# A change to a kernel

A Trainium2 kernel in raw Bass. Each change is traced through the code before it is run; then its result is given, and at the end why.

## The inputs

From the reference program:

~~~python
kernel_name = 'mk_hybrid_d1_jaxref_r8_e1bbb4'
~~~

The reference program's inputs, by name, type and shape:

~~~text
L0_attn_a_x: float32 [4, 512, 128]
L0_attn_a_Wq: float32 [128, 128]
L0_attn_a_bq: float32 [128]
L0_attn_a_Wk: float32 [128, 128]
L0_attn_a_bk: float32 [128]
L0_attn_a_Wv: float32 [128, 128]
L0_attn_a_bv: float32 [128]
L0_attn_a_Wo: float32 [128, 128]
L0_attn_a_bo: float32 [128]
L0_attn_b_Wqkv_w: float32 [3072, 128]
L0_attn_b_Wqkv_b: float32 [3072]
L0_attn_b_Wo_w: float32 [128, 1024]
L0_attn_b_Wo_b: float32 [128]
L0_attn_b_ghost: float32 [16]
L0_ffn_W_r: float32 [128, 128]
L0_ffn_W_k: float32 [128, 128]
L0_ffn_W_v: float32 [128, 128]
L0_ffn_mu_r: float32 [128]
L0_ffn_mu_k: float32 [128]
~~~

## The kernel

This version passes the check below. Parts that the changes do not touch are left out, as marked.

~~~python
from contextlib import ExitStack
import concourse.bass as bass
from concourse import mybir
F32 = mybir.dt.float32
F32R = mybir.dt.float32r
BF16 = mybir.dt.bfloat16
ALU = mybir.AluOpType
ACT = mybir.ActivationFunctionType
AX_X = mybir.AxisListType.X
P = 128
B = 4
S = 512
TILES = S // P
EPS = 1e-5
HEADS = 16
HD_A = P // HEADS
GROUP = 4
GROUPS = HEADS // GROUP
BLK = GROUP * HD_A
SCALE_A = HD_A ** -0.5
M_ROWS = 3 * BLK
HD_B = 64
PAIRS = HEADS // 2
SCALE_B = HD_B ** -0.5
CAUSAL = TILES * (TILES + 1) // 2 * P
ROW_AT = [P * i * (i + 1) // 2 for i in range(TILES + 1)]
COL_AT = [sum((TILES - k) * P for k in range(n)) for n in range(TILES + 1)]
UNITS = [(0,), (1,), (2, 3)]
def nth(b, per, n):
    count = b * per + n
    return max(count, 0) if isinstance(b, int) else count
def each_batch(engine, batch):
    batch(0, False, True, True)
    with engine.Fori(1, B - 1) as b:
        batch(b, True, True, True)
    batch(B - 1, True, True, False)
    batch(B, True, False, False)
class Chip:
    def __init__(self, nc, ctx):
        self.nc, self.ctx = nc, ctx
    def sb(self, name, shape, dt=F32):
        return self.ctx.enter_context(self.nc.sbuf_tensor(name, shape, dt))
    def sems(self, *names):
        return [self.ctx.enter_context(self.nc.semaphore(n)) for n in names]
def memory(c):
    c.ps = c.ctx.enter_context(c.nc.psum_tensor("ps", [P, 8, 512], F32))
# ... lines 47 to 136 left out
def setup(c, d):
# ... lines 138 to 142 left out
    with c.nc.Block() as block:
# ... lines 144 to 154 left out
        def _(act):
            for dst, src in ((c.ident[:], d["ident"]), (c.bka[:], d["bka"]), (c.head_mask[:], d["head_mask"]),
                             (c.bqa[:], d["bqa"]), (c.bva[:], d["bva"].partition_broadcast(P))):
                act.dma_start(dst, src).then_inc(c.first_loaded, 16)
            act.dma_start(c.boa[:], d["boa"].partition_broadcast(P)).then_inc(c.boa_loaded, 16)
            act.dma_start(c.woa[:], d["woa"]).then_inc(c.woa_loaded, 16)
            act.wait_ge(c.first_loaded, 6 * 16)
        @block.vector
        def _(dve):
            n = 0
# ... lines 165 to 227 left out
def ln_pool(c, pool, l, b):
    k = l * B + b
    pool.wait_ge(c.ln_mean, nth(k, TILES, TILES))
    pool.tensor_tensor(c.var_eps[:], c.mean_var[:, :, 1], c.eps[:], ALU.add).then_inc(c.ln_eps, 1)
    pool.wait_ge(c.ln_eps, k + 1)
    pool.wait_ge(c.ln_xn, nth(k, TILES, 0))
    pool.tensor_tensor(c.rstd[:], c.var_eps[:], c.minus_half[:], ALU.pow).then_inc(c.ln_rstd, 1)
def ln_tensor(c, pe, l, b, bank):
    k = l * B + b
    for t in range(TILES):
        pe.wait_ge(c.ln_xn, nth(k, TILES, t + 1))
        mm = pe.transpose(c.ps[:, bank, t * P:(t + 1) * P], c.xn[:, t, :], c.ident[:])
    mm.then_inc(c.ln_turned, 1)
def three_passes(pe, out, lhs, rhs):
    (lh, ll), (rh, rl) = lhs, rhs
    pe.matmul(out, lh, rh, start=True, stop=False)
    pe.matmul(out, ll, rh, start=False, stop=False)
    return pe.matmul(out, lh, rl, start=False, stop=True)
def add_bias(c, pool, l, b, bias):
    pool.wait_ge(c.ln_xn, nth(l * B + b, TILES, TILES))
    x_b = c.x_res[:, bass.ds(b * TILES, TILES), :]
    pool.tensor_tensor(x_b, x_b, bias[:].rearrange("p (a d) -> p a d", a=1).broadcast_to([P, TILES, P]),
                       ALU.add).then_inc(c.x_bias, 1)
class Mixing:
    def __init__(self, c, f):
# ... lines 253 to 259 left out
        self.dx, self.xr, self.xk, self.gated, self.relu_k, self.k_act, self.tanh_r = \
            [flat[:, n:n + S] for n in at]
    def norm_and_value(self, pe, b, prev=True, own=True):
        c, ps, k = self.c, self.c.ps, self.f * B + b
        if own:
            pe.wait_ge(c.r_tanh, k)
            ln_tensor(c, pe, self.l, b, 0)
        if prev:
            pe.wait_ge(c.kact_ok, k)
            for t in range(TILES):
                mm = pe.matmul(ps[:, 1, t * P:(t + 1) * P], self.k_act[:, t * P:(t + 1) * P], c.wv[:],
                               start=True, stop=True)
            mm.then_inc(c.v_ps, 1)
    def key_and_receptance(self, pe, b):
        c, ps, k = self.c, self.c.ps, self.f * B + b
        pe.wait_ge(c.gated_ok, k)
        pe.wait_ge(c.xk_ok, k + 1)
        pe.matmul(ps[:, 1, :], c.wk[:], self.xk, start=True, stop=True).then_inc(c.k_ps, 1)
        pe.wait_ge(c.xr_ok, k + 1)
        pe.wait_ge(c.xt_ok, k + 1)
        for t in range(TILES):
            mm = pe.matmul(ps[:, 0, t * P:(t + 1) * P], self.xr[:, t * P:(t + 1) * P], c.wr[:],
                           start=True, stop=True)
        mm.then_inc(c.r_ps, 1)
    def statistics(self, dve, b):
        if self.f == 0:
            dve.wait_ge(self.c.a_added, b + 1)
        else:
            dve.wait_ge(self.c.b_added, TILES * (b + 1))
        ln_statistics(self.c, dve, self.l, b)
    def vector(self, dve, b, prev=True, own=True, more=True):
        c, ps, k = self.c, self.c.ps, self.f * B + b
        xt, dx, gated = c.xt, self.dx, self.gated
        if own:
            ln_normalise(c, dve, self.l, b)
        if more:
            self.statistics(dve, b + 1)
        if own:
            dve.wait_ge(c.xt_ok, k + 1)
            dve.wait_ge(c.xr_ok, k)
            dve.tensor_tensor(dx, xt[:, 1:S + 1], xt[:, 0:S], ALU.subtract).then_inc(c.dx_ok, 1)
        if prev:
            dve.wait_ge(c.r_tanh, k)
            dve.wait_ge(c.v_ps, k)
            dve.wait_ge(c.f_added, k - 1)
            dve.scalar_tensor_tensor(out=gated, in0=self.tanh_r, scalar=1.0, in1=ps[:, 1, :],
                                     op0=ALU.add, op1=ALU.mult).then_inc(c.gated_ok, 1)
        if own:
            dve.wait_ge(c.dx_ok, k + 1)
            dve.wait_ge(c.k_ps, k)
            dve.scalar_tensor_tensor(out=self.xk, in0=dx, scalar=c.mu[:, 1:2], in1=xt[:, 0:S],
                                     op0=ALU.mult, op1=ALU.add).then_inc(c.xk_ok, 1)
            dve.wait_ge(c.r_ps, k)
            dve.scalar_tensor_tensor(out=self.xr, in0=dx, scalar=c.mu[:, 0:1], in1=xt[:, 0:S],
                                     op0=ALU.mult, op1=ALU.add).then_inc(c.xr_ok, 1)
        if prev:
            dve.wait_ge(c.gated_ok, k)
            x_b = c.x_res[:, (b - 1) * TILES:b * TILES, :]
            dve.scalar_tensor_tensor(out=x_b, in0=gated.rearrange("p (t d) -> p t d", t=TILES),
                                     scalar=0.5, in1=x_b, op0=ALU.mult, op1=ALU.add).then_inc(c.f_added, 1)
    def keep_input(self, act, b):
        c, ps, k = self.c, self.c.ps, self.f * B + b
        act.wait_ge(c.ln_turned, self.l * B + b + 1)
        act.wait_ge(c.xr_ok, k)
        act.activation(c.xt[:, 1:S + 1], ps[:, 0, :], ACT.Copy).then_inc(c.xt_ok, 1)
    def activations(self, act, b):
        c, ps, k = self.c, self.c.ps, self.f * B + b
        act.wait_ge(c.k_ps, k + 1)
        act.wait_ge(c.kact_ok, k)
        act.activation(self.relu_k, ps[:, 1, :], ACT.Relu).then_inc(c.k_relu, 1)
        act.wait_ge(c.k_relu, k + 1)
        act.wait_ge(c.v_ps, k)
        act.activation(self.k_act, self.relu_k, ACT.Square).then_inc(c.kact_ok, 1)
        act.wait_ge(c.r_ps, k + 1)
        act.wait_ge(c.gated_ok, k)
        act.activation(self.tanh_r, ps[:, 0, :], ACT.Tanh, scale=0.5).then_inc(c.r_tanh, 1)
    def pool(self, pool, b):
        ln_pool(self.c, pool, self.l, b)
# ... lines 338 to 342 left out
def last_mixing(c, f, out):
    mix, last = Mixing(c, f), B - 1
    with c.nc.Block() as block:
        @block.tensor
        def _(pe):
            mix.norm_and_value(pe, last)
            mix.key_and_receptance(pe, last)
            mix.norm_and_value(pe, B, own=False)
        @block.vector
        def _(dve):
            mix.statistics(dve, last)
            mix.vector(dve, last, more=False)
            mix.vector(dve, B, own=False, more=False)
        @block.scalar
        def _(act):
            mix.keep_input(act, last)
            mix.activations(act, last)
        @block.gpsimd
        def _(pool):
            mix.pool(pool, last)
        @block.sync
        def _(sp):
            mix.store(sp, out, (B - 2, B - 1))
            sp.wait_ge(c.out_stored, B * 16)
def attention_a(c, d):
    nc, ps = c.nc, c.ps
    MAXIMA = HEADS * TILES
    HALVES = HEADS * 2
    def k_stack(g, j):
        return c.stack[:, GROUP * (g % 2) + j, :]
    def q_stack(g):
        return c.q_stack[:, g % GROUPS, :]
    def probs(g, j):
        return c.probs[:, GROUP * (g % 2) + j, :]
    mix = Mixing(c, 0)
    VALUES_AT = (5, 8, 12, 15)
    NORM_AT = ((0, 5), (0, 14), (1, 9))
    KEY_AT = ((0, 9), (1, 2), (2, 9))
    with nc.Block() as block:
        @block.tensor
        def _(pe):
            def project_k(b, g):
                three_passes(pe, ps[:, 7, :], (c.wka_hi[:, g % GROUPS, :], c.wka_lo[:, g % GROUPS, :]), (c.xn_hi[:], c.xn_lo[:]))\
                    .then_inc(c.ka_ps, 1)
            def project_q(b, g):
                pe.wait_ge(c.ka_lo, nth(b, GROUPS, g + 1))
                three_passes(pe, ps[:, 7, :], (c.wqa_hi[:, g % GROUPS, :], c.wqa_lo[:, g % GROUPS, :]), (c.xn_hi[:], c.xn_lo[:]))\
                    .then_inc(c.qa_ps, 1)
            def project_values(b):
                pe.wait_ge(c.qa_lo, nth(b, GROUPS, 3))
                for t in range(TILES):
                    tok = slice(t * P, (t + 1) * P)
                    mm = three_passes(pe, ps[:, 7, tok], (c.xn_hi[:, tok], c.xn_lo[:, tok]),
                                      (c.wva_hi[:], c.wva_lo[:]))
                mm.then_inc(c.va_ps, 1)
            def scores(b, g, i):
                j, qt = divmod(i, TILES)
                n = 16 * g + i
                if i == 0:
                    pe.wait_ge(c.qa_lo, nth(b, GROUPS, g + 1))
                if qt == 0 and j == 0:
                    pe.wait_ge(c.km_dve, nth(b, GROUPS, g + 1))
                elif qt == 0:
                    pe.wait_ge(c.km_act, nth(b, HEADS - GROUPS, (GROUP - 1) * g + j))
                pe.wait_ge(c.n_max, nth(b, MAXIMA, n - 1))
                pe.matmul(ps[:, n % 2, :], q_stack(g)[:, qt * P:(qt + 1) * P], k_stack(g, j),
                          start=True, stop=True).then_inc(c.n_ps, 1)
            def turn_maxima(b, g):
                pe.wait_ge(c.m_lo, nth(b, GROUPS, g + 1))
# ... lines 412 to 415 left out
            def scores_turned(b, g, i):
# ... lines 417 to 422 left out
                mm = pe.matmul(ps[:, 2 + 2 * (half % 2) + kt % 2, :], k_stack(g, j)[:, kt * P:(kt + 1) * P],
                               q_stack(g), start=True, stop=True)
                if kt % 2 == 1:
                    mm.then_inc(c.t_ps, 1)
            def times_values(b, g, kt):
                if kt == 0:
                    pe.wait_ge(c.va_ok, nth(b, 1, 1 if g >= 0 else 0))
                    pe.wait_ge(c.t_exp, nth(b, HALVES, 8 * g + 8))
                    pe.wait_ge(c.oa_sb, nth(b, GROUPS, g))
                for j in range(GROUP):
                    mm = pe.matmul(ps[BLK * j:BLK * (j + 1), 6, :], c.v_a[:, kt, (GROUP * g + j) % HEADS, :],
                                   probs(g, j)[:, kt * S:(kt + 1) * S], start=(kt == 0), stop=(kt == TILES - 1))
                if kt == TILES - 1:
                    mm.then_inc(c.oa_ps, 1)
# ... lines 437 to 441 left out
            def turn_batch(b):
# ... lines 443 to 445 left out
                mm.then_inc(c.at_turned, 1)
            def output_product(b):
                pe.wait_ge(c.at_sb, nth(b, 1, 0))
                for t in range(TILES):
                    mm = pe.matmul(ps[:, 7, t * P:(t + 1) * P], c.a_chan[:, t * P:(t + 1) * P], c.woa[:],
                                   start=True, stop=True)
                mm.then_inc(c.woa_ps, 1)
            def step(b, s, prev, own, more):
                if prev if s == 0 else own:
                    maxima_at = 2 if s == 3 else 1
                else:
                    maxima_at = None
                output_at = (6 if s == 3 else 4) if (own if s == 3 else prev) else None
                k_at, q_at = (9, 13) if s == 3 else (6, 11)
                following = own and (s < 3 or more)
                for i in range(16):
                    if own:
                        scores(b, s, i)
                    if own and prev and s == 3 and i == 0:
                        output_product(b)
                    if i == maxima_at:
                        if not own:
                            pe.wait_ge(c.oa_tok, nth(b, GROUPS, -3))
                        elif s == 2:
                            pe.wait_ge(c.va_ok, nth(b, 1, 1))
                        else:
                            pe.wait_ge(c.qa_lo, nth(b, GROUPS, s + 1))
                            if s == 3:
                                pe.wait_ge(c.a_added, nth(b, 1, 0))
                        turn_maxima(b, s - 1)
                    g, ti = divmod(16 * (s - 1) + i - 3, 16)
                    if own and g >= 0 or prev and g < 0:
                        scores_turned(b, g, ti)
                    if own and more and s == 3 and i == 4:
                        pe.wait_ge(c.m_set, nth(b, GROUPS, s))
                        ln_tensor(c, pe, 0, b + 1, 7)
                    if i == output_at:
                        if own and more and s == 3:
                            pe.wait_ge(c.xn_lo_ok, b + 2)
                        elif s == 0 or own:
                            pe.wait_ge(c.m_set, nth(b, GROUPS, s))
                        pe.wait_ge(c.oa_tok, nth(b, GROUPS, s - 3))
                        turn_output(b, s - 3)
                    if following and i == k_at:
                        pe.wait_ge(c.m_set, nth(b, GROUPS, s))
                        pe.wait_ge(c.qa_lo, nth(b, GROUPS, s + 1))
                        pe.wait_ge(c.oa_tok, nth(b, GROUPS, s - 2))
                        project_k(b, s + 1)
                    if following and i == q_at:
                        project_q(b, s + 1)
                    if (own if s >= 2 else prev) and i in VALUES_AT:
                        times_values(b, s - 2, VALUES_AT.index(i))
                    if own and s == 1 and i == 15:
                        project_values(b)
                    if not own and (s, i) in NORM_AT:
                        k = NORM_AT.index((s, i))
                        mix.norm_and_value(pe, k, prev=k > 0)
                    if not own and (s, i) in KEY_AT:
                        mix.key_and_receptance(pe, KEY_AT.index((s, i)))
                    if prev and s == 2 and i == 15:
                        if own:
                            pe.wait_ge(c.qa_lo, nth(b, GROUPS, 4))
                        turn_batch(b)
                if prev and not own and s == 2:
                    output_product(b)
            ln_tensor(c, pe, 0, 0, 7)
            pe.wait_ge(c.xn_lo_ok, 1)
# ... lines 513 to 515 left out
            def batch(b, prev, own, more):
                if not own:
                    pe.wait_ge(c.later_loaded, 8 * 16)
                for s in range(GROUPS if own else GROUPS - 1):
                    step(b, s, prev, own, more)
            each_batch(pe, batch)
        @block.vector
        def _(dve):
            def k_low(b, g):
# ... lines 525 to 535 left out
            def mask_keys(b, g):
                dve.wait_ge(c.ka_lo, nth(b, GROUPS, g + 1))
                dve.wait_ge(c.t_ps, nth(b, HALVES, 8 * (g - 2) + 2))
                dve.tensor_scalar(k_stack(g, 0), c.k_group[:].bitcast(F32), c.head_mask[:, 0:1], None,
                                  ALU.mult).then_inc(c.km_dve, 1)
            def maximum(b, g, i):
# ... lines 542 to 544 left out
                if i == 0:
                    dve.wait_ge(c.m_lo, nth(b, GROUPS, g))
                dve.tensor_reduce(c.neg_max[:, j, qt:qt + 1], ps[:, n % 2, :], AX_X, ALU.max, negate=True)\
                   .then_inc(c.n_max, 1)
            def split_maxima(b, g):
# ... lines 550 to 554 left out
                dve.tensor_tensor(c.max_cols[:, :, 0:GROUP, 1], nm, c.max_cols[:, :, 0:GROUP, 0],
                                  ALU.subtract).then_inc(c.m_lo, 1)
            def divide(b, g):
                at = BLK * (g % GROUPS)
                o = ps[:, 7, :].rearrange("p (t j d) -> p t j d", t=TILES, j=GROUP)
                dve.wait_ge(c.oa_turned, nth(b, GROUPS, g + 1))
                dve.reciprocal(c.inv_a[:], o[:, :, :, HD_A]).then_inc(c.oa_inv, 1)
                dve.wait_ge(c.oa_inv, nth(b, GROUPS, g + 1))
                if g == 0:
                    dve.wait_ge(c.at_turned, nth(b, 1, 0))
                dve.tensor_tensor(c.a_tok[:, :, at:at + BLK].rearrange("p t (j d) -> p t j d", j=GROUP),
                                  o[:, :, :, 0:HD_A],
                                  c.inv_a[:].rearrange("p t (j a) -> p t j a", a=1)
                                  .broadcast_to([P, TILES, GROUP, HD_A]), ALU.mult).then_inc(c.oa_tok, 1)
            def keep_values(b):
                dve.wait_ge(c.va_ps, nth(b, 1, 1))
                dve.wait_ge(c.oa_ps, nth(b, GROUPS, 0))
                dve.tensor_tensor(c.v_a[:, :, :, 0:HD_A],
                                  ps[:, 7, :].rearrange("p (t h d) -> p t h d", t=TILES, h=HEADS),
                                  c.bva[:].rearrange("p (a h d) -> p a h d", a=1, h=HEADS)
                                  .broadcast_to([P, TILES, HEADS, HD_A]), ALU.add).then_inc(c.va_ok, 1)
            def add_output(b):
                dve.wait_ge(c.woa_ps, nth(b, 1, 0))
                dve.wait_ge(c.x_bias, nth(b, 1, 0))
                x_b = c.x_res[:, bass.ds((b - 1) * TILES, TILES), :]
                dve.tensor_tensor(x_b, ps[:, 7, :].rearrange("p (t d) -> p t d", t=TILES), x_b, ALU.add)\
                   .then_inc(c.a_added, 1)
            def input_low(b):
                dve.wait_ge(c.xn_hi_ok, b + 1)
                dve.tensor_tensor(c.xn_lo[:], ps[:, 7, :], c.xn_hi[:].bitcast(F32), ALU.subtract)\
                   .then_inc(c.xn_lo_ok, 1)
            ln_statistics(c, dve, 0, 0)
            ln_normalise(c, dve, 0, 0)
            input_low(0)
            k_low(-1, 4)
            mask_keys(-1, 4)
            q_low(-1, 4)
            dve.wait_ge(c.x_loaded, (B - 1) * 16)
            def batch(b, prev, own, more):
                if not own:
                    dve.wait_ge(c.later_loaded, 8 * 16)
                    dve.wait_ge(c.wb_low, 3)
                    mix.statistics(dve, 0)
                    divide(b, -3)
                    mix.vector(dve, 0, prev=False)
                    mix.vector(dve, 1)
                    divide(b, -2)
                    mix.vector(dve, 2, more=False)
                    divide(b, -1)
                    add_output(b)
                    return
                for s in range(GROUPS):
                    following = s < 3 or more
                    for i in range(16):
                        maximum(b, s, i)
                        if i == (7 if s == 3 else 5) and (prev or s == 3):
                            divide(b, s - 3)
                        if i == (11 if s == 3 else 8) and following:
                            k_low(b, s + 1)
                        if s < 3 and i == 14:
                            q_low(b, s + 1)
                            mask_keys(b, s + 1)
                        if prev and s == 3 and i == 0:
                            add_output(b)
                        if more and s == 2 and i == 13:
                            ln_statistics(c, dve, 0, b + 1)
                        if more and s == 3 and i == 1:
                            ln_normalise(c, dve, 0, b + 1)
                        if more and s == 3 and i == 5:
                            input_low(b + 1)
                    if more and s == 3:
                        q_low(b, s + 1)
                        mask_keys(b, s + 1)
                    split_maxima(b, s)
                    if s == 1:
                        keep_values(b)
            each_batch(dve, batch)
        @block.scalar
        def _(act):
            def k_high(b, g):
# ... lines 635 to 646 left out
            def mask_keys(b, g, j):
                act.wait_ge(c.ka_lo, nth(b, GROUPS, g + 1))
                act.wait_ge(c.t_ps, nth(b, HALVES, 8 * (g - 2) + 2 * j + 2))
                act.activation(k_stack(g, j), c.k_group[:].bitcast(F32), ACT.Copy, scale=c.head_mask[:, j:j + 1])\
                   .then_inc(c.km_act, 1)
# ... lines 652 to 654 left out
            def exponentials(b, g, n):
                half = 8 * g + n
                act.wait_ge(c.t_ps, nth(b, HALVES, half + 1))
                if n == 0:
                    act.wait_ge(c.oa_ps, nth(b, GROUPS, g - 1))
                at = 2 + 2 * (half % 2)
                col = 2 * (n % 2) * S
                act.activation(probs(g, n // 2)[:, col:col + 2 * S].rearrange("p (k n) -> p k n", k=2),
                               ps[:, at:at + 2, :], ACT.Exp, scale=SCALE_A).then_inc(c.t_exp, 1)
# ... lines 664 to 666 left out
                act.activation(c.o_sb[:], ps[:, 6, :], ACT.Copy).then_inc(c.oa_sb, 1)
            def keep_turned(b):
                act.wait_ge(c.at_turned, nth(b, 1, 0))
                act.activation(c.a_chan[:], ps[:, 7, :], ACT.Copy).then_inc(c.at_sb, 1)
            def input_high(b):
                act.wait_ge(c.ln_turned, b + 1)
                act.wait_ge(c.qa_ps, nth(b, GROUPS, 0))
                act.wait_ge(c.va_ps, nth(b, 1, 0))
                act.activation(c.xn_hi[:], ps[:, 7, :], ACT.Copy).then_inc(c.xn_hi_ok, 1)
            input_high(0)
            k_high(-1, 4)
            q_high(-1, 4)
            mask_keys(-1, 4, 1)
            def batch(b, prev, own, more):
                if not own:
                    act.wait_ge(c.wb_low, 3)
                for s in range(GROUPS if own else GROUPS - 1):
                    following = own and (s < 3 or more)
                    before = own if s >= 2 else prev
                    last = own if s >= 1 else prev
                    if before:
                        exponentials(b, s - 2, 6)
                    if last:
                        set_maxima(b, s - 1)
                    if before:
                        exponentials(b, s - 2, 7)
                    for n in range(6):
                        if own and n < 2:
                            mask_keys(b, s, n + 2)
                        if last:
                            exponentials(b, s - 1, n)
                        if not own and (s, n) in ((0, 1), (0, 5), (1, 2)):
                            mix.keep_input(act, 0 if n == 1 else 1 if n == 5 else 2)
                        if not own and (s, n) in ((0, 4), (1, 1)):
                            mix.activations(act, s)
                        if following and s == 3 and n == 0:
                            input_high(b + 1)
                        if following and n == (3 if s == 3 else 1):
                            k_high(b, s + 1)
                        if following and n == (5 if s == 3 else 3):
                            q_high(b, s + 1)
                    if prev and s == 2:
                        keep_turned(b)
                    if not own and s == 2:
                        mix.activations(act, 2)
                    if following:
                        mask_keys(b, s + 1, 1)
                    if before:
                        keep_output(b, s - 2)
            each_batch(act, batch)
        @block.sync
        def _(sp):
            later_loads(c, sp, d)
        @block.gpsimd
        def _(pool):
            ln_pool(c, pool, 0, 0)
            pool.wait_ge(c.boa_loaded, 16)
            add_bias(c, pool, 0, 0, c.boa)
            split_later_weights(c, pool)
            def batch(b, prev, own, more):
                if not own:
                    for s in range(3):
                        mix.pool(pool, s)
                if more:
                    ln_pool(c, pool, 0, b + 1)
                    add_bias(c, pool, 0, b + 1, c.boa)
            each_batch(pool, batch)
def attention_b(c, out):
    nc, ps = c.nc, c.ps
    SCORES = PAIRS * TILES
    mix = Mixing(c, 1)
    before, last = Mixing(c, 0), B - 1
    flat = c.probs[:].rearrange("p s n -> p (s n)")
    def part(p, which):
        return c.stack[:, 4 * (p % 2) + which, :]
    def p_at(p, a):
        at = (2 * (p % 2) + a) * CAUSAL
        return flat[:, at:at + CAUSAL]
    def pt_at(p, a):
        at = (4 + 2 * (p % 2) + a) * CAUSAL
        return flat[:, at:at + CAUSAL]
    def out_at(p):
        at = 8 * CAUSAL + (p % PAIRS) * S
        return flat[:, at:at + S]
    def unit_columns(u):
        return COL_AT[UNITS[u][0]], sum(TILES - k for k in UNITS[u]) * P
    def unit_bank(a, u):
        return 4 + (3 * a + u) % 2
    VALUE_STEPS = (0, 1, 3, 4)
    def values_before_step(p):
        return 2 * sum(1 for v in VALUE_STEPS if v < p)
    def values_for(p):
        return 0 if p < 0 else TILES if p < PAIRS // 2 else 2 * TILES
    def value_tile(n):
        return n % TILES, n // TILES
    with nc.Block() as block:
        @block.tensor
        def _(pe):
            def project(p, which, bank, done):
                col = which * HEADS * HD_B + (p % PAIRS) * P
                three_passes(pe, ps[:, bank, :], (c.wb_hi[:, col:col + P], c.wb_lo[:, col:col + P]),
                             (c.xn_hi[:], c.xn_lo[:])).then_inc(done, 1)
            def scores(b, p, i):
# ... lines 770 to 775 left out
                for q_part, k_part in ((0, 2), (1, 2), (0, 3)):
                    for a in range(2):
                        rows = slice(HD_B * a, HD_B * (a + 1))
                        pe.matmul(ps[:, 2 * (i % 2) + a, 0:w], part(p, q_part)[rows, q], part(p, k_part)[rows, 0:w],
                                  start=(q_part, k_part) == (0, 2), stop=False)
                for a in range(2):
                    mm = pe.matmul(ps[:, 2 * (i % 2) + a, i * P:w], c.ident_bf[:], c.causal_bf[:],
                                   start=False, stop=True)
                mm.then_inc(c.s_ps, 1)
            def turn(b, p, a, u):
# ... lines 786 to 804 left out
                mm.then_inc(c.xp_ps, 1)
            def turn_reciprocals(b, p):
                pe.wait_ge(c.inv_sb, nth(b, PAIRS, p))
                pe.wait_ge(c.wide_ok, nth(b, PAIRS, p + 1))
# ... lines 809 to 811 left out
                mm.then_inc(c.inv_turned, 1)
            def times_values(b, p, kt):
                if kt == 0:
                    pe.wait_ge(c.vb_ok, nth(b, 2 * TILES, values_for(p)))
                    pe.wait_ge(c.ob_sb, nth(b, PAIRS, p))
                    pe.wait_ge(c.xp_act, nth(b, HEADS, 2 * p + 2))
                    pe.wait_ge(c.xp_dve, nth(b, 2 * HEADS, 4 * p + 4))
                w = (TILES - kt) * P
                for a in range(2):
                    h = (2 * p + a) % HEADS
                    mm = pe.matmul(ps[HD_B * a:HD_B * (a + 1), 6, kt * P:S], c.v_b[:, kt, h * HD_B:(h + 1) * HD_B],
                                   pt_at(p, a)[:, COL_AT[kt]:COL_AT[kt] + w],
                                   start=(kt == 0), stop=(kt == TILES - 1))
                if kt == TILES - 1:
                    mm.then_inc(c.ob_ps, 1)
            def project_values(b, p, n):
# ... lines 828 to 831 left out
                three_passes(pe, ps[:, 4 + n % 2, :], (c.xn_hi[:, tok], c.xn_lo[:, tok]),
                             (c.wb_hi[:, col:col + S], c.wb_lo[:, col:col + S])).then_inc(c.vb_ps, 1)
            def output_product(b, t, own):
                if t == 0:
                    pe.wait_ge(c.ob_sb, nth(b, PAIRS, 0))
                if t < 2:
                    pe.wait_ge(c.xp_dve, nth(b, 2 * HEADS, 7 + t if own else 0))
                else:
                    pe.wait_ge(c.b_added, nth(b, TILES, t - 5))
                for p in range(PAIRS):
                    mm = pe.matmul(ps[:, 4 + t % 2, 0:P], out_at(p)[:, t * P:(t + 1) * P],
                                   c.wob[:, p, :], start=(p == 0), stop=(p == PAIRS - 1))
                mm.then_inc(c.wob_ps, 1)
            def step(b, p, prev, own, more):
                turns = own if p >= 1 else prev
                values = own if p >= 2 else prev
                following = own and p + 1 < PAIRS
                ahead = more and p + 1 == PAIRS
                if own:
                    scores(b, p, 0)
                if following or ahead:
                    pe.wait_ge(c.inv_sb, nth(b, PAIRS, p - 2))
                    pe.wait_ge(c.kb_lo, nth(b, PAIRS, p + 1))
                if following:
                    project(p + 1, 0, 7, c.qb_ps)
                if ahead:
                    ln_tensor(c, pe, 2, b + 1, 7)
                if turns:
                    turn(b, p - 1, 0, 0)
                    turn(b, p - 1, 0, 1)
                if own:
                    scores(b, p, 1)
                if values:
                    times_values(b, p - 2, 0)
                if turns:
                    turn(b, p - 1, 0, 2)
                if following:
                    pe.wait_ge(c.qb_lo, nth(b, PAIRS, p + 2))
                    project(p + 1, 1, 7, c.kb_ps)
                if ahead:
                    pe.wait_ge(c.xn_lo_ok, B + b + 2)
                    project(p + 1, 0, 7, c.qb_ps)
                if not own and p > 0:
                    mix.key_and_receptance(pe, p - 1)
                if own:
                    scores(b, p, 2)
                if turns:
                    turn(b, p - 1, 1, 0)
                    turn(b, p - 1, 1, 1)
                if values:
                    times_values(b, p - 2, 1)
                if ahead:
                    pe.wait_ge(c.qb_lo, nth(b, PAIRS, p + 2))
                    project(p + 1, 1, 7, c.kb_ps)
                if own:
                    scores(b, p, 3)
                if values and not ahead:
                    if own:
                        pe.wait_ge(c.kb_lo, nth(b, PAIRS, min(p + 2, PAIRS)))
                    turn_reciprocals(b, p - 2)
                if turns:
                    turn(b, p - 1, 1, 2)
                if values:
                    times_values(b, p - 2, 2)
                    times_values(b, p - 2, 3)
                if ahead:
                    pe.wait_ge(c.kb_lo, nth(b, PAIRS, p + 2))
                    turn_reciprocals(b, p - 2)
                if own and p in VALUE_STEPS:
                    for n in (0, 1):
                        project_values(b, p, values_before_step(p) + n)
                if not own:
                    mix.norm_and_value(pe, p, prev=p > 0)
                if prev and p == 2:
                    for t in range(TILES):
                        output_product(b, t, own)
                if not own and p == 2:
                    mix.key_and_receptance(pe, p)
            before.norm_and_value(pe, last)
            before.key_and_receptance(pe, last)
            ln_tensor(c, pe, 2, 0, 7)
            before.norm_and_value(pe, B, own=False)
            pe.wait_ge(c.xn_lo_ok, B + 1)
            project(PAIRS, 0, 7, c.qb_ps)
            pe.wait_ge(c.qb_lo, 1)
            project(PAIRS, 1, 7, c.kb_ps)
            pe.wait_ge(c.gated_ok, B)
            def batch(b, prev, own, more):
                for p in range(PAIRS if own else 3):
                    step(b, p, prev, own, more)
            each_batch(pe, batch)
        @block.vector
        def _(dve):
            def low(b, p, which, hi_ready, done):
                dve.wait_ge(hi_ready, nth(b, PAIRS, p + 1))
                dve.scalar_tensor_tensor(out=part(p, 2 * which + 1), in0=ps[:, 7, :],
                                         scalar=c.bqkb[:, which, p % PAIRS:p % PAIRS + 1], in1=part(p, 2 * which).bitcast(F32),
                                         op0=ALU.add, op1=ALU.subtract).then_inc(done, 1)
            def maxima(b, p, i):
                n = TILES * p + i
                at = 2 * (i % 2)
                dve.wait_ge(c.s_ps, nth(b, SCORES, n + 1))
                if i == 0:
                    dve.wait_ge(c.s_exp, nth(b, 2 * SCORES, 8 * (p - 7)))
                dve.tensor_reduce(c.neg_max_b[:, 2 * p:2 * p + 2, i], ps[:, at:at + 2, 0:(i + 1) * P], AX_X,
                                  ALU.max, negate=True).then_inc(c.s_max, 1)
            def copy_turned(b, p, a, u):
                col, w = unit_columns(u)
                dve.wait_ge(c.xp_ps, nth(b, 3 * HEADS, 6 * p + 3 * a + u + 1))
                dve.wait_ge(c.ob_ps, nth(b, PAIRS, p - 1))
                dve.tensor_copy(pt_at(p, a)[:, col:col + w], ps[:, unit_bank(a, u), 0:w]).then_inc(c.xp_dve, 1)
            def reciprocals(b, p):
                heads = slice((2 * p) % HEADS, (2 * p) % HEADS + 2)
                dve.wait_ge(c.s_exp, nth(b, 2 * SCORES, 8 * p + 8))
                dve.wait_ge(c.wide_ok, nth(b, PAIRS, p))
                dve.tensor_tensor(c.den_b[:], c.sum_b[:, heads, :],
                                  c.ghost[:, heads].rearrange("p (a b) -> p a b", b=1)
                                  .broadcast_to([P, 2, TILES]), ALU.add).then_inc(c.den_ok, 1)
                dve.wait_ge(c.den_ok, nth(b, PAIRS, p + 1))
                dve.reciprocal(c.inv_b[:], c.den_b[:]).then_inc(c.inv_ok, 1)
            def finish(b, p):
                dve.wait_ge(c.ob_ps, nth(b, PAIRS, p + 1))
                dve.wait_ge(c.inv_sb, nth(b, PAIRS, p + 1))
                if p == 0:
                    dve.wait_ge(c.wob_ps, nth(b, TILES, 0))
                dve.tensor_tensor(out_at(p), ps[:, 6, :], c.inv_chan[:], ALU.mult).then_inc(c.ob_sb, 1)
            def keep_values(b, n):
                kt, half = value_tile(n)
                dve.wait_ge(c.vb_ps, nth(b, 2 * TILES, n + 1))
                dve.wait_ge(c.ob_ps, nth(b, PAIRS, 0 if half else -PAIRS // 2))
                dve.tensor_tensor(c.v_b[:, kt, half * S:(half + 1) * S], ps[:, 4 + n % 2, :],
                                  c.bvb[:, half * S:(half + 1) * S], ALU.add).then_inc(c.vb_ok, 1)
            def add_output(b, t):
                dve.wait_ge(c.wob_ps, nth(b, TILES, t - 3))
                dve.wait_ge(c.x_bias, B + b)
                x_t = c.x_res[:, bass.ds((b - 1) * TILES + t, 1), :].rearrange("p a d -> p (a d)")
                dve.tensor_tensor(x_t, ps[:, 4 + t % 2, 0:P], x_t, ALU.add).then_inc(c.b_added, 1)
            def input_low(b):
                dve.wait_ge(c.xn_hi_ok, B + b + 1)
                dve.tensor_tensor(c.xn_lo[:], ps[:, 7, :], c.xn_hi[:].bitcast(F32), ALU.subtract)\
                   .then_inc(c.xn_lo_ok, 1)
            def step(b, p, prev, own, more):
                turns = own if p >= 1 else prev
                following = own and p + 1 < PAIRS
                ahead = more and p + 1 == PAIRS
                if own:
                    maxima(b, p, 0)
                if own if p >= 3 else prev:
                    finish(b, p - 3)
                if following:
                    low(b, p + 1, 0, c.qb_hi, c.qb_lo)
                if turns:
                    copy_turned(b, p - 1, 0, 1)
                if ahead:
                    input_low(b + 1)
                if own:
                    maxima(b, p, 1)
                if turns:
                    copy_turned(b, p - 1, 0, 2)
                    reciprocals(b, p - 1)
                if more and p + 2 == PAIRS:
                    dve.wait_ge(c.f_added, B)
                    ln_statistics(c, dve, 2, b + 1)
                if own:
                    maxima(b, p, 2)
                if following:
                    low(b, p + 1, 1, c.kb_hi, c.kb_lo)
                if ahead:
                    low(b, p + 1, 0, c.qb_hi, c.qb_lo)
                if turns:
                    copy_turned(b, p - 1, 1, 1)
                if ahead:
                    low(b, p + 1, 1, c.kb_hi, c.kb_lo)
                if own:
                    maxima(b, p, 3)
                if turns:
                    copy_turned(b, p - 1, 1, 2)
                if more and p + 2 == PAIRS:
                    ln_normalise(c, dve, 2, b + 1)
                if own and p in VALUE_STEPS:
                    for n in (0, 1):
                        keep_values(b, values_before_step(p) + n)
                if not own:
                    mix.vector(dve, p, prev=p > 0, more=p < 2)
                if prev and p == 2:
                    for t in range(TILES):
                        add_output(b, t)
            before.statistics(dve, last)
            before.vector(dve, last, more=False)
            dve.wait_ge(c.f_added, 1)
            ln_statistics(c, dve, 2, 0)
            ln_normalise(c, dve, 2, 0)
            before.vector(dve, B, own=False, more=False)
            input_low(0)
            low(-1, PAIRS, 0, c.qb_hi, c.qb_lo)
            low(-1, PAIRS, 1, c.kb_hi, c.kb_lo)
            def batch(b, prev, own, more):
                if not own:
                    mix.statistics(dve, 0)
                for p in range(PAIRS if own else 3):
                    step(b, p, prev, own, more)
            each_batch(dve, batch)
        @block.scalar
        def _(act):
            def high(b, p, which, ps_ready, done):
                act.wait_ge(ps_ready, nth(b, PAIRS, p + 1))
                act.wait_ge(c.s_ps, nth(b, SCORES, TILES * (p - 1)))
                act.activation(part(p, 2 * which), ps[:, 7, :], ACT.Identity, bias=c.bqkb[:, which, p % PAIRS:p % PAIRS + 1])\
                   .then_inc(done, 1)
            def exponentials(b, p, i):
                w = (i + 1) * P
                act.wait_ge(c.s_max, nth(b, SCORES, TILES * p + i + 1))
                if i == 0:
                    act.wait_ge(c.xp_ps, nth(b, 3 * HEADS, 6 * (p - 1)))
                    act.wait_ge(c.den_ok, nth(b, PAIRS, p - 4))
                for a in range(2):
                    h = 2 * p + a
                    act.activation(p_at(p, a)[:, ROW_AT[i]:ROW_AT[i] + w], ps[:, 2 * (i % 2) + a, 0:w], ACT.Exp,
                                   bias=c.neg_max_b[:, h, i:i + 1], accum_out=c.sum_b[:, h, i:i + 1])\
                       .then_inc(c.s_exp, 1)
            def copy_turned(b, p, a):
                act.wait_ge(c.xp_ps, nth(b, 3 * HEADS, 6 * p + 3 * a + 1))
                act.wait_ge(c.ob_ps, nth(b, PAIRS, p - 1))
                act.activation(pt_at(p, a)[:, 0:S], ps[:, unit_bank(a, 0), :], ACT.Copy).then_inc(c.xp_act, 1)
            def reciprocal_rows(b, p):
                act.wait_ge(c.inv_turned, nth(b, PAIRS, p + 1))
                act.wait_ge(c.ob_sb, nth(b, PAIRS, p))
                act.activation(c.inv_chan[:], ps[:, 7, :], ACT.Copy).then_inc(c.inv_sb, 1)
            def input_high(b):
                act.wait_ge(c.ln_turned, 2 * B + b + 1)
                act.wait_ge(c.vb_ps, nth(b, 2 * TILES, 0))
                act.wait_ge(c.kb_ps, nth(b, PAIRS, 0))
                act.activation(c.xn_hi[:], ps[:, 7, :], ACT.Copy).then_inc(c.xn_hi_ok, 1)
            def step(b, p, prev, own, more):
                turns = own if p >= 1 else prev
                values = own if p >= 2 else prev
                following = own and p + 1 < PAIRS
                ahead = more and p + 1 == PAIRS
                if own:
                    exponentials(b, p, 0)
                if following:
                    high(b, p + 1, 0, c.qb_ps, c.qb_hi)
                if ahead:
                    input_high(b + 1)
                if turns:
                    copy_turned(b, p - 1, 0)
                if not own and p > 0:
                    mix.activations(act, p - 1)
                if own:
                    exponentials(b, p, 1)
                if following:
                    high(b, p + 1, 1, c.kb_ps, c.kb_hi)
                if ahead:
                    high(b, p + 1, 0, c.qb_ps, c.qb_hi)
                if turns:
                    copy_turned(b, p - 1, 1)
                if own:
                    exponentials(b, p, 2)
                if values and not ahead:
                    reciprocal_rows(b, p - 2)
                if ahead:
                    high(b, p + 1, 1, c.kb_ps, c.kb_hi)
                if own:
                    exponentials(b, p, 3)
                if ahead:
                    reciprocal_rows(b, p - 2)
                if not own:
                    mix.keep_input(act, p)
                if not own and p == 2:
                    mix.activations(act, p)
            before.keep_input(act, last)
            before.activations(act, last)
            input_high(0)
            high(-1, PAIRS, 0, c.qb_ps, c.qb_hi)
            high(-1, PAIRS, 1, c.kb_ps, c.kb_hi)
            def batch(b, prev, own, more):
                for p in range(PAIRS if own else 3):
                    step(b, p, prev, own, more)
            each_batch(act, batch)
        @block.sync
        def _(sp):
            mix.store(sp, out, (0, 1))
        @block.gpsimd
        def _(pool):
            def widen(b, p):
                pool.wait_ge(c.inv_ok, nth(b, PAIRS, p + 1))
                pool.wait_ge(c.inv_turned, nth(b, PAIRS, p))
                pool.tensor_tensor(c.inv_wide[:], c.inv_b[:].rearrange("p a (t d) -> p t a d", d=1)
                                   .broadcast_to([P, TILES, 2, HD_B]),
                                   c.zero[:].rearrange("p (a b d) -> p a b d", a=1, b=1)
                                   .broadcast_to([P, TILES, 2, HD_B]), ALU.add).then_inc(c.wide_ok, 1)
            before.pool(pool, last)
            ln_pool(c, pool, 2, 0)
            add_bias(c, pool, 2, 0, c.bob)
            def batch(b, prev, own, more):
                if prev:
                    widen(b, -1)
                if not own:
                    for p in range(3):
                        mix.pool(pool, p)
                if own:
                    for p in range(PAIRS - 1):
                        if more and p == PAIRS - 3:
                            ln_pool(c, pool, 2, b + 1)
                        widen(b, p)
                if more:
                    add_bias(c, pool, 2, b + 1, c.bob)
            each_batch(pool, batch)
def build(nc, d, out):
    with ExitStack() as ctx:
        c = Chip(nc, ctx)
        memory(c)
        semaphores(c)
        setup(c, d)
        attention_a(c, d)
        attention_b(c, out)
        last_mixing(c, 1, out)
def kernel(**inputs):
    import numpy as np
    import concourse.bacc as bacc
    from concourse.bass_utils import run_bass_kernel_spmd
    a = {k: np.asarray(v) for k, v in inputs.items()}
    def stacked(w):
        t = w.T.reshape(P, GROUPS, BLK)
        return np.concatenate([t, t, t, np.zeros_like(t)], axis=2)
    def stacked_bias(v, fill):
        t = v.reshape(GROUPS, BLK).T
        return np.concatenate([t, t, t, np.full_like(t, fill)], axis=0)
    rows = np.arange(P)
    block, at = rows // BLK, rows % BLK
    head_mask = np.stack([np.where(block < 3, at // HD_A == j, at // 2 == j) for j in range(GROUP)], axis=1)
# ... lines 1163 to 1178 left out
    arrays = {k: np.ascontiguousarray(v) for k, v in arrays.items()}
    nc = bacc.Bacc("TRN2", target_bir_lowering=False, num_devices=1)
    d = {k: nc.dram_tensor("in_" + k, v.shape, mybir.dt.from_np(v.dtype), kind="ExternalInput").ap()
         for k, v in arrays.items()}
    out = nc.dram_tensor("out", (B, S, P), F32, kind="ExternalOutput").ap()
    build(nc, d, out)
    r = run_bass_kernel_spmd(nc, [{"in_" + k: v for k, v in arrays.items()}], core_ids=[0])
    return r.results[0]["out"]
~~~

## The check

Each version is built for the chip and then run in the instruction-level simulator with its race detector on. The run must end, and the outputs must be finite and agree with the reference within bounds. A version can fail by a data race, a semaphore race, a deadlock, NaN or inf, wrong values, a read of memory that it has not written, or a refusal by the build. The simulator fills memory that was never written with NaN and refuses most reads of bytes that still belong to an earlier tile.

## Change 1, to the kernel above

~~~diff
--- before.py
+++ after.py
@@ -376,8 +376,8 @@
         return c.probs[:, GROUP * (g % 2) + j, :]
     mix = Mixing(c, 0)
     VALUES_AT = (5, 8, 12, 15)
-    NORM_AT = ((0, 5), (0, 14), (1, 9))
-    KEY_AT = ((0, 9), (1, 2), (2, 9))
+    NORM_AT = ((0, 5), (1, 5), (1, 13))
+    KEY_AT = ((0, 12), (1, 9), (2, 9))
     with nc.Block() as block:
         @block.tensor
         def _(pe):
@@ -597,8 +597,8 @@
                     mix.statistics(dve, 0)
                     divide(b, -3)
                     mix.vector(dve, 0, prev=False)
+                    divide(b, -2)
                     mix.vector(dve, 1)
-                    divide(b, -2)
                     mix.vector(dve, 2, more=False)
                     divide(b, -1)
                     add_output(b)
@@ -695,9 +695,9 @@
                             mask_keys(b, s, n + 2)
                         if last:
                             exponentials(b, s - 1, n)
-                        if not own and (s, n) in ((0, 1), (0, 5), (1, 2)):
-                            mix.keep_input(act, 0 if n == 1 else 1 if n == 5 else 2)
-                        if not own and (s, n) in ((0, 4), (1, 1)):
+                        if not own and (s, n) in ((0, 1), (1, 1), (1, 5)):
+                            mix.keep_input(act, s if n == 1 else 2)
+                        if not own and (s, n) in ((0, 4), (1, 3)):
                             mix.activations(act, s)
                         if following and s == 3 and n == 0:
                             input_high(b + 1)
@@ -871,8 +871,6 @@
                 if ahead:
                     pe.wait_ge(c.xn_lo_ok, B + b + 2)
                     project(p + 1, 0, 7, c.qb_ps)
-                if not own and p > 0:
-                    mix.key_and_receptance(pe, p - 1)
                 if own:
                     scores(b, p, 2)
                 if turns:
@@ -900,13 +898,9 @@
                 if own and p in VALUE_STEPS:
                     for n in (0, 1):
                         project_values(b, p, values_before_step(p) + n)
-                if not own:
-                    mix.norm_and_value(pe, p, prev=p > 0)
-                if prev and p == 2:
+                if own and prev and p == 2:
                     for t in range(TILES):
                         output_product(b, t, own)
-                if not own and p == 2:
-                    mix.key_and_receptance(pe, p)
             before.norm_and_value(pe, last)
             before.key_and_receptance(pe, last)
             ln_tensor(c, pe, 2, 0, 7)
@@ -916,8 +910,28 @@
             pe.wait_ge(c.qb_lo, 1)
             project(PAIRS, 1, 7, c.kb_ps)
             pe.wait_ge(c.gated_ok, B)
+            def finish(b):
+                step(b, 0, True, False, False)
+                mix.norm_and_value(pe, 0, prev=False)
+                times_values(b, -1, 0)
+                times_values(b, -1, 1)
+                turn_reciprocals(b, -1)
+                times_values(b, -1, 2)
+                times_values(b, -1, 3)
+                mix.key_and_receptance(pe, 0)
+                mix.norm_and_value(pe, 1)
+                output_product(b, 0, False)
+                mix.key_and_receptance(pe, 1)
+                output_product(b, 1, False)
+                mix.norm_and_value(pe, 2)
+                output_product(b, 2, False)
+                mix.key_and_receptance(pe, 2)
+                output_product(b, 3, False)
             def batch(b, prev, own, more):
-                for p in range(PAIRS if own else 3):
+                if not own:
+                    finish(b)
+                    return
+                for p in range(PAIRS):
                     step(b, p, prev, own, more)
             each_batch(pe, batch)
         @block.vector
@@ -1011,8 +1025,6 @@
                 if own and p in VALUE_STEPS:
                     for n in (0, 1):
                         keep_values(b, values_before_step(p) + n)
-                if not own:
-                    mix.vector(dve, p, prev=p > 0, more=p < 2)
                 if prev and p == 2:
                     for t in range(TILES):
                         add_output(b, t)
@@ -1025,10 +1037,27 @@
             input_low(0)
             low(-1, PAIRS, 0, c.qb_hi, c.qb_lo)
             low(-1, PAIRS, 1, c.kb_hi, c.kb_lo)
+            def last_steps(b):
+                finish(b, -3)
+                copy_turned(b, -1, 0, 1)
+                mix.statistics(dve, 0)
+                copy_turned(b, -1, 0, 2)
+                reciprocals(b, -1)
+                copy_turned(b, -1, 1, 1)
+                copy_turned(b, -1, 1, 2)
+                finish(b, -2)
+                mix.vector(dve, 0, prev=False)
+                finish(b, -1)
+                mix.vector(dve, 1)
+                add_output(b, 0)
+                mix.vector(dve, 2, more=False)
+                for t in range(1, TILES):
+                    add_output(b, t)
             def batch(b, prev, own, more):
                 if not own:
-                    mix.statistics(dve, 0)
-                for p in range(PAIRS if own else 3):
+                    last_steps(b)
+                    return
+                for p in range(PAIRS):
                     step(b, p, prev, own, more)
             each_batch(dve, batch)
         @block.scalar
@@ -1075,8 +1104,6 @@
                     input_high(b + 1)
                 if turns:
                     copy_turned(b, p - 1, 0)
-                if not own and p > 0:
-                    mix.activations(act, p - 1)
                 if own:
                     exponentials(b, p, 1)
                 if following:
@@ -1095,17 +1122,26 @@
                     exponentials(b, p, 3)
                 if ahead:
                     reciprocal_rows(b, p - 2)
-                if not own:
-                    mix.keep_input(act, p)
-                if not own and p == 2:
-                    mix.activations(act, p)
             before.keep_input(act, last)
             before.activations(act, last)
             input_high(0)
             high(-1, PAIRS, 0, c.qb_ps, c.qb_hi)
             high(-1, PAIRS, 1, c.kb_ps, c.kb_hi)
+            def last_steps(b):
+                copy_turned(b, -1, 0)
+                copy_turned(b, -1, 1)
+                reciprocal_rows(b, -2)
+                mix.keep_input(act, 0)
+                reciprocal_rows(b, -1)
+                mix.activations(act, 0)
+                for n in (1, 2):
+                    mix.keep_input(act, n)
+                    mix.activations(act, n)
             def batch(b, prev, own, more):
-                for p in range(PAIRS if own else 3):
+                if not own:
+                    last_steps(b)
+                    return
+                for p in range(PAIRS):
                     step(b, p, prev, own, more)
             each_batch(act, batch)
         @block.sync
@@ -1124,11 +1160,13 @@
             ln_pool(c, pool, 2, 0)
             add_bias(c, pool, 2, 0, c.bob)
             def batch(b, prev, own, more):
+                if not own:
+                    mix.pool(pool, 0)
                 if prev:
                     widen(b, -1)
                 if not own:
-                    for p in range(3):
-                        mix.pool(pool, p)
+                    mix.pool(pool, 1)
+                    mix.pool(pool, 2)
                 if own:
                     for p in range(PAIRS - 1):
                         if more and p == PAIRS - 3:
~~~

### Trace

1. Hunks in order.
 - NORM_AT/KEY_AT: moves PE mixing calls in the tail (b=4) of `attention_a`; banks 0 and 1, `ln_turned`, `v_ps`, `k_ps`, `r_ps`.
 - DVE tail of A: `divide(b, -2)` goes ahead of `mix.vector(dve, 1)`; bank 7, `inv_a`, `a_tok`, `oa_tok`.
 - ACT tail of A: `keep_input` at (0,1), (1,1), (1,5); `activations` at (0,4), (1,3).
 - PE of B: mixing leaves `step`; new `finish(b)` interleaves values, reciprocals, mixing and output products; banks 0, 1, 4, 5, 6, 7.
 - DVE of B: `last_steps` replaces three steps; `ob_sb`, `xp_dve`, `b_added`.
 - ACT of B: `last_steps`; `xp_act`, `inv_sb`, `inv_chan`.
 - Pool of B: `mix.pool(pool, 0)` goes ahead of `widen(b, -1)`.

2. Call arguments on ACT in A. Pairs (0,1), (1,1) give `s if n == 1`, so 0 and 1; (1,5) gives 2. Activations at (0,4), (1,3) give 0 and 1, then 2 after `keep_turned`. PE order is norm 0 (0,5), key 0 (0,12), norm 1 (1,5), key 1 (1,9), norm 2 (1,13), key 2 (2,9). Each of the three runs once, in order.

3. Can A deadlock in s=0? At i=5 PE has issued turned scores ti=2. ACT runs exp(-1,0), exp(-1,1), then `keep_input(0)`. DVE passes `divide(b,-3)` on `turn_output` at (0,4), normalises, and norm 0 follows. ACT's `activations(0)` needs `k_ps` 1 from (0,12), and exp(-1,4) before it needs half 4, whose second matmul is ti=9 at i=12. In the loop body `scores_turned` precedes `key_and_receptance`, so half 4 is out before key 0 waits. Key 0 needs `xk_ok` 1 and `xr_ok` 1 from `vector(0)`, which runs before `divide(-2)`. Then exp(-1,5) frees half 7's banks for (1,1). No cycle appears among the printed waits; the waits inside `scores_turned` are left out.

4. Does the moved `divide(b,-2)` block something that its producer needs? It waits `oa_turned` 16-2+1=15, from `turn_output(b,-2)` at (1,4). That call waits `oa_tok` 14, given by `divide(-3)`, and `o_sb` comes from `keep_output(b,-2)` at the end of ACT's s=0, now ahead of `keep_input(1)`. Norm 1 now sits at (1,5), after (1,4). Had norm 1 remained at (0,14), it would have waited on a normalise behind this divide; the moved tuple removes that.

5. Remainder of A. At (1,5) `times_values(b,-1,0)` waits `t_exp` for half 7; ACT runs exp 6 and 7 before n=1, and halves 6 and 7 are issued by (1,2). Norm 1 waits `r_tanh` 1, `kact_ok` 1; both come from `activations(0)`. `vector(1)` gets `xt_ok` 2, `v_ps` 1; key 1 waits `gated_ok` 1, `xk_ok` 2, `xr_ok` 2. ACT's `activations(1)` gets `k_ps` 2, then `keep_input(2)` gets norm 2 at (1,13). `keep_output(-1)` waits for (1,15). At (2,4) `turn_output(-1)` needs `oa_tok` 15, done. Key 2 needs `vector(2)` only. `divide(-1)`, `turn_batch`, `keep_turned`, `output_product`, `add_output` follow as a chain, with `activations(2)` after `keep_turned` having `k_ps` 3 already coming from (2,9).

6. Bank 7 in A: who overwrites it between turn and divide? The next writer is `turn_output(b,-1)`, held by `oa_tok` 15, which is exactly the completion of `divide(-2)`. Ordered on either divide position.

7. B, PE `step(b,0,True,False,False)`: turns of pair -1, all four values of pair -2, `turn_reciprocals(-2)`. With `own` False no scores or projections. Needed `wide_ok` is 31, given by `widen(b,6)` of batch 3. Pool now first waits for `ln_mean` of k=12, from `statistics(0)` on DVE. That sits behind `finish(-3)` and one `copy_turned`, which need `ob_ps` 30, `inv_sb` 30 (earlier batch) and turn (0,1). None depends on `widen(-1)`. Pool then meets `widen(-1)`: `inv_ok` 32 from `reciprocals(-1)`, `inv_turned` 31. Pool 1 waits on `statistics(1)` within `vector(0)`. No circle.

8. Could norm 0 on PE, placed before `times_values(-1)`, stall? It needs normalise 0, after DVE `finish(-2)`: `ob_ps` 31 from the step, `inv_sb` 31 from `reciprocal_rows(-2)`, which ACT runs before `keep_input(0)`. `reciprocal_rows(-2)` needs `ob_sb` 30. Satisfied. `vector(0)` then completes with k=4 counts already present. PE `times_values(-1,0)` waits `ob_sb` 31, `xp_act` 64, `xp_dve` 128: all four DVE copies precede `finish(-2)`. ACT `reciprocal_rows(-1)` waits `inv_turned` 32 and `ob_sb` 31; DVE `finish(-1)` waits `ob_ps` 32, `inv_sb` 32. ACT reaches `activations(0)` only afterwards, while key 0 comes after the values on PE. Runs through.

9. Interleaved mixing and output. Norm 1 needs `r_tanh` 5 and `vector(1)`'s normalise, following `finish(-1)`. Output 0 waits `ob_sb` 32; `add_output(0)` waits `wob_ps` 13. Key 1 needs `gated_ok` 5, `xk_ok` 6, `xr_ok` 6. Norm 2 needs the normalise behind `add_output(0)`, whose output 0 is already earlier on PE. Output 2 waits `b_added` 13 = `add_output(0)`. Key 2 waits `gated_ok` 6. Output 3 waits `b_added` 14 = `add_output(1)`, after `vector(2)`, and output 1 precedes it. ACT's alternating keep and activate matches that order. Final counts: `wob_ps` 16, `b_added` 16, as `last_mixing` requires.

10. Bank 4 and 5: does output 0 race an ACT copy? It waits only for DVE's `xp_dve`, but PE earlier waited `xp_act` 64 in `times_values(-1,0)`. Output 2 reuses bank 4 behind `b_added` 13, output 3 bank 5 behind 14. Bank 0 is rewritten by `ln_tensor` behind `r_tanh`, and by receptance behind `xt_ok`; bank 1 by V behind `kact_ok`, and by key behind `gated_ok`. Bank 7 for `turn_reciprocals(-1)` waits `inv_sb` 31; bank 6 waits `ob_sb` 31.

11. Do mixing buffers overlap live regions? Their offsets in `__init__` are left out. What moved can still be judged: the mixing writes now come later relative to `times_values` and turns. Output products now end after key 2, but the passing kernel had already written all seven mixing buffers (batches 0 and 1) before them while `out_at` data was live, so such an overlap would be visible there. `finish(-1)` now precedes `vector(1)`, yet earlier `vector(0)` data and other `out_at` slots coexisted with it as well.

12. x_res: `add_output(0)` writes tile 12 while `vector(1)` and `vector(2)` update batches 0 and 1; disjoint. `statistics(1)` and `(2)` need `b_added` 8 and 12, both earlier. `x_bias` 8 is present. `f_added` keeps its order 5, 6. Local `finish(b)` on PE and `finish(b, p)` on DVE are separate closures.

13. Weighing: no cycle, lost wait or miscounted semaphore shows. The riskiest new access is output product 2 writing bank 4 between mixing calls; it is closed by `pe.wait_ge(c.b_added, nth(b, TILES, t - 5))` with `add_output(b, 0)` placed before `mix.vector(dve, 2, more=False)`. The residue is the unseen helper waits and aliasing. The forecast is a pass.

Verdict before the run: it passes the check (chance of passing: 88 in 100).

### Result

The version passed the check.

## Why change 1 passed

A near version deadlocked:

~~~text
DeadlockException: Deadlock detected!
simulate(): machine quiescent with 32 timeline(s) still parked — deadlock:
  core 0 I-1693: parked on SemWait { wait: SyncWait { sync_type: semaphore, id: 120, ant_name: Some("ln_xn"), wait_mode: sem_ge_imm, wait_value: Some(21), wait_reg: None }, receive_overhead_ns: 29 }
  core 0 I-2688: parked on SemWait { wait: SyncWait { sync_type: semaphore, id: 145, ant_name: Some("oa_turned"), wait_mode: sem_ge_imm, wait_value: Some(15), wait_reg: None }, receive_overhead_ns: 7 }
[cut]
~~~

From that version to this one:

~~~diff
--- before.py
+++ after.py
@@ -377,6 +377,6 @@
     mix = Mixing(c, 0)
     VALUES_AT = (5, 8, 12, 15)
-    NORM_AT = ((0, 5), (1, 2), (1, 12))
-    KEY_AT = ((0, 12), (1, 8), (2, 9))
+    NORM_AT = ((0, 5), (1, 5), (1, 13))
+    KEY_AT = ((0, 12), (1, 9), (2, 9))
     with nc.Block() as block:
         @block.tensor
@@ -596,7 +596,10 @@
                     dve.wait_ge(c.wb_low, 3)
                     mix.statistics(dve, 0)
-                    for s in range(3):
-                        divide(b, s - 3)
-                        mix.vector(dve, s, prev=s > 0, more=s < 2)
+                    divide(b, -3)
+                    mix.vector(dve, 0, prev=False)
+                    divide(b, -2)
+                    mix.vector(dve, 1)
+                    mix.vector(dve, 2, more=False)
+                    divide(b, -1)
                     add_output(b)
                     return
~~~

The easiest place to break is the A tail, where PE and DVE each run in a fixed order. DVE runs `divide(b, -2)` before `mix.vector(dve, 1)`. That divide waits for `oa_turned` 15, which `turn_output` gives at (1,4). Norm 1 on PE waits for `ln_xn` 21 (4·5+1), which comes from the normalise in `vector(1)`, behind that divide. With `NORM_AT = ((0, 5), (1, 5), (1, 13))`, PE issues the turn first, so both waits can be met.

The near version had norm 1 at (1, 2). PE parked on `ln_xn` 21 two positions before the turn, and DVE parked on `oa_turned` 15. These are the two printed waits, and they form a circle. The rule comes from the code: a wait stops everything behind it on that engine's stream.

The DVE hunk removes a second circle. In the near loop `divide(b, -1)` stood before `vector(2)`. It needs the turn at (2,4), while norm 2 stood at (1, 12) and needed `vector(2)`'s normalise. That circle alone was not run. Here `mix.vector(dve, 2, more=False)` comes first, so (1, 13) is safe.

In B, each `add_output` finds its `output_product` already ahead on PE, and `b_added` 13 and 14 hold banks 4 and 5.

The trace in hindsight. The forecast was right. Step 4 decided it, with `oa_turned` 15 and norm 1 placed after (1,4). Step 5 never compares norm 2 with `divide(-1)`.

False in step 5: "Key 2 needs `vector(2)` only". It also waits for `xt_ok` 3 from ACT. False in step 9: "`wob_ps` 16, `b_added` 16, as `last_mixing` requires". Its printed waits ask for `b_added` 16, not `wob_ps`. False in step 10: "It waits only for DVE's `xp_dve`". Output 0 also waits for `ob_sb` 32.

Steps 3 and 11 rested on left-out lines (`scores_turned`, `__init__`). The simulator pass settles those doubts for this run, not for the chip.

To carry over. When calls are reordered in the tail of a kernel with one fixed instruction stream per engine, place each moved wait against its producer. Then check that nothing ahead of that producer on its own engine needs an instruction standing behind the moved wait.
